# A change to a kernel

A Trainium2 kernel in raw Bass. Each change is traced through the code before it is run; then its result is given, and at the end why.

## The inputs

From the reference program:

~~~python
kernel_name = 'mk_seq_preln_d1_jaxref_r4_00af31'
~~~

The reference program's inputs, by name, type and shape:

~~~text
L0_attn_x: float32 [4, 2048, 256]
L0_attn_Wq: float32 [256, 256]
L0_attn_bq: float32 [256]
L0_attn_Wk: float32 [256, 256]
L0_attn_bk: float32 [256]
L0_attn_Wv: float32 [256, 256]
L0_attn_bv: float32 [256]
L0_attn_Wo: float32 [256, 256]
L0_attn_bo: float32 [256]
L0_ffn_W_r: float32 [256, 256]
L0_ffn_W_k: float32 [256, 256]
L0_ffn_W_v: float32 [256, 256]
L0_ffn_mu_r: float32 [256]
L0_ffn_mu_k: float32 [256]
~~~

## The kernel

This version passes the check below. Parts that the changes do not touch are left out, as marked.

~~~python
from contextlib import ExitStack
import concourse.bass as bass
from concourse import mybir
F32 = mybir.dt.float32
F16 = mybir.dt.float16
I32 = mybir.dt.int32
ALU = mybir.AluOpType
ACT = mybir.ActivationFunctionType
AX = mybir.AxisListType
P = 128
B, N, C, H = 4, 2048, 256, 16
D = C // H
KH = C // P
TB = 512
TT = TB // P
BLOCKS = B * N // TB
BPB = N // TB
G = 4
UNITS = B * H // G
QB = N // TB
ITS = UNITS * QB
CH = N // P
# ... lines 23 to 25 left out
SR = len(PAIRS) * D
MR = SR + PARTS
HALF = P // 2
GP = G // 2
QRING = 4
# ... lines 31 to 40 left out
DMA = 16
class Steps:
# ... lines 43 to 45 left out
    def start(self, eng):
        eng.sem_inc(self.sem, self.CREDIT * len(self.names))
    def done(self, ins):
        ins.then_inc(self.sem, 1)
    def done_alone(self, eng):
        eng.sem_inc(self.sem, 1)
    def value(self, block, name):
        return (block + self.CREDIT) * len(self.names) + self.names.index(name) + 1
    def wait(self, eng, block, name):
        eng.wait_ge(self.sem, self.value(block, name))
# ... lines 56 to 63 left out
class AttendInputs:
    K_INC, Q_INC, V_INC = DMA * LOADS, DMA * len(PAIRS) * 2, DMA
    def __init__(self, ctx, nc, q_d, k_d, kd_d, v_d):
# ... lines 67 to 69 left out
        self.qs = ctx.enter_context(nc.sbuf_tensor("a_qs", [P, QRING, GP * TB], F16))
# ... lines 71 to 89 left out
    def load_k(self, sp, piece):
        seq, kh, channels, buf, rows, pair = self.place_of(piece)
        self.rows_of_k(sp, self.ks[rows, buf, pair, :], self.k_d[seq, kh, :, channels, :], self.s_k)
    def load_kd(self, sp, piece):
        seq, kh, channels, buf, rows, pair = self.place_of(piece)
        self.rows_of_k(sp, self.kd[rows, buf, pair, :], self.kd_d[seq, kh, :, channels, TB:2 * TB], self.s_kd)
    def load_q(self, sp, it):
        seq, grp, qb = it // (G * QB), (it // QB) % G, it % QB
# ... lines 98 to 127 left out
    def first(self, sp, blk):
# ... lines 129 to 141 left out
            self.first_kd(sp, 2 * (n - 7) + 1)
class MixInputs:
    HH = H // KH
# ... lines 145 to 150 stand in the diff
        def sem(name):
            return ctx.enter_context(nc.semaphore(name))
        def two(name, shape):
# ... lines 154 to 159 left out
        self.w_sb = {n: sb(f"m_w{n}", [P, KH, C]) for n in "orkv"}
# ... lines 161 to 163 left out
        self.x_sb = two("x", [P, TT, C])
        self.num, self.rden, self.hT = (two(n, [P, KH, TB]) for n in ("num", "rden", "hT"))
        self.den, self.inv = sb("m_den", [P, B, self.W]), sb("m_inv", [P, B, self.W])
        self.o_sb = sb("a_o", [P, TB])
        self.ident = sb("m_ident", [P, P])
        self.rest = {n: sb(f"m_rest{n}", [P, KH]) for n in ("mk", "mr")}
        self.x_late = [sb(f"m_x{n}", [P, TT, C]) for n in range(2, 4)]
        self.xn, self.xT = two("xn", [P, TT, C]), two("xT", [P, KH, TB + 1])
# ... lines 172 to 174 left out
        self.gate, self.y = ([t[:, s, :, :] for s in range(2)] for t in (self.gates, self.ys))
        self.x1 = [self.whole[n // 2][:, n % 2 * 2:n % 2 * 2 + 2, :].rearrange("p a b -> p (a b)").rearrange(
            "p (t c) -> p t c", c=C) for n in range(4)] + [t[:, :, :] for t in self.x_late]
        self.mixed = {n: [self.split[s][:, i, :].rearrange("p (k t) -> p k t", k=KH) for s in range(2)]
                      for i, n in enumerate(("mk", "mr"))}
# ... lines 180 to 183 left out
        self.ln = Steps(sem("m_s_ln"), PAIR_STEPS[:-2 * TT] + ["offset"])
        self.an = Steps(sem("m_s_an"), [f"norm{t}" for t in range(TT)])
        self.pt = Steps(sem("m_s_pt"), ["turned0", "turned1"])
        self.at = Steps(sem("m_s_at"), ["xT0", "xT1"] + [f"{n}{k}" for n in ("mk", "mr") for k in range(KH)])
        self.vb = Steps(sem("m_s_vb"), ["prev"] + [f"{n}{k}" for n in ("mk", "mr") for k in range(KH)])
        self.gy = Steps(sem("m_s_gy"), ["y"])
        self.s_rest = sem("m_s_rest")
        self.s_w, self.s_gate, self.s_inv = sem("m_s_w"), sem("m_s_gate"), sem("m_s_inv")
        self.s_bo, self.s_bias = sem("m_s_bo"), sem("m_s_bias")
        self.s_den, self.s_rden = ([sem(f"m_s_{n}{seq}") for seq in range(B)] for n in ("den", "rden"))
        self.s_head, self.s_x = ([sem(f"m_s_{n}{s}") for s in range(2)] for n in ("head", "x"))
        self.s_num, self.s_oe = sem("a_s_out"), sem("a_s_oe")
        self.dx = Steps(sem("m_s_dx"), ["x10", "x11"])
# ... lines 197 to 199 left out
    def load_constants(self, sp):
        for n, src in self.weights.items():
            sp.dma_start(self.w_sb[n][:, :, :], src.rearrange("(k p) n -> p k n", p=P)).then_inc(self.s_w, DMA)
        for n, src in self.columns.items():
            sp.dma_start(self.col[n][:, :], src).then_inc(self.s_w, DMA)
        sp.dma_start(self.bo_sb[:, :], self.bo.rearrange("(o c) -> o c", o=1).to_broadcast([P, C])
                     ).then_inc(self.s_w, DMA)
# ... lines 207 to 217 stand in the diff
        s, seq, tok = blk % 2, blk // BPB, bass.ds((blk % BPB) * TB, TB)
        if blk >= 2:
            self.gf.wait(sp, blk - 2, "h1")
        for k in range(KH):
            heads = slice(k * self.HH, (k + 1) * self.HH)
            sp.dma_start(self.num[s][:, k, :], self.sums_d[seq, heads, 0:D, tok]).then_inc(self.s_head[s], DMA)
            sp.dma_start(self.rden[s][:, k, :], self.rden_d[seq, heads, tok].unsqueeze(1).to_broadcast(
                [self.HH, D, TB])).then_inc(self.s_head[s], DMA)
    def load_x(self, sp, blk):
        if blk >= 2:
            self.dx.wait(sp, blk - 2, "x11")
        sp.dma_start(self.x_sb[blk % 2][:, :, :], self.x_v[blk, :, :, :]).then_inc(self.s_x[blk % 2], DMA)
# ... lines 230 to 249 left out
    def project_bias(self, te, bank):
        te.wait_ge(self.s_bias, KH)
        for k in range(KH):
            mm = te.matmul(bank, self.bv_sb[:, k, :], self.w_sb["o"][:, k, :], start=(k == 0), stop=(k == KH - 1))
        mm.then_inc(self.s_bo, 1)
    def add_bias(self, dve, bank):
        dve.wait_ge(self.s_bo, 1)
        dve.tensor_tensor(self.bo_sb[:, :], self.bo_sb[:, :], bank, ALU.add).then_inc(self.s_bias, 1)
# ... lines 258 to 276 left out
        ve, half, root = (self.work[:, n, :] for n in range(3))
# ... lines 278 to 289 left out
    def newton(self, dve, pair):
        ve, root, sq, z, offset = (self.work[:, n, :] for n in (0, 2, 3, 4, 5))
        last = "seed"
        for n in range(3):
# ... lines 294 to 300 left out
            last = f"newton{n}c"
        self.ln.wait(dve, pair, last)
        self.ln.done(dve.scalar_tensor_tensor(out=offset, in0=self.mv[:, :, 0], scalar=-1.0, in1=root, op0=ALU.mult,
                                         op1=ALU.mult))
# ... lines 305 to 325 left out
    def first_turned(self, dve, blk, banks):
        s = blk % 2
        for k in range(KH):
            self.pt.wait(dve, blk, f"turned{k}")
            self.at.done(dve.tensor_copy(self.xT[s][:, k, 1:TB + 1], banks[k]))
        for n in ("mk", "mr"):
            for k in range(KH):
                self.at.wait(dve, blk, f"xT{k}")
                self.at.done(dve.tensor_scalar(self.mixed[n][s][:, k, :], self.xT[s][:, k, 1:TB + 1],
                                               self.col[n][:, k:k + 1], None, ALU.mult))
    def project(self, te, blk, t, bank):
        if t == 0:
            self.gf.wait(te, blk, "h1")
        for k in range(KH):
            mm = te.matmul(bank[:, (t % 2) * C:(t % 2 + 1) * C], self.hT[blk % 2][:, k, t * P:(t + 1) * P],
# ... lines 341 to 343 left out
    def turn(self, te, blk, banks):
        for t in range(TT):
            self.an.wait(te, blk, f"norm{t}")
            for h in range(KH):
                mm = te.transpose(banks[h][:, t * P:(t + 1) * P], self.xn[blk % 2][:, t, h * P:(h + 1) * P],
# ... lines 349 to 353 left out
    def free_ahead(self, te, n):
        if n == 2:
            te.wait_ge(self.s_bias, KH + 1)
        elif 2 < n < 7:
            self.dx.wait(te, (n - 3) // 2, f"x1{(n - 3) % 2}")
        elif 6 < n < 11:
            self.at.wait(te, (n - 7) // 2, f"xT{(n - 7) % 2}")
        elif n == 11:
            self.dx.wait(te, 2, "x10")
def stage_attend(ctx, nc, psum, x, wqT, wkT, wvT, bq, bk, q_d, k_d, kd_d, v_d, sums_d, inputs, ahead):
    LEAD = 3
    STEPS = ITS * CH
    SPAN = 8
    PERIODS = STEPS // SPAN
    FULL, LESS = 16, 14
    LARGER = (3, 13)
    COPY_AT = (1, 13)
    EXPS_BEFORE = (1, 12)
    COPIES = 2 * (PERIODS - LEAD)
    PACKS = FULL * LEAD + LESS * (PERIODS - LEAD)
    FILLS = 2 * SPAN + len(COPY_AT)
    PLAIN = [(t, kb) for t in range(TT) for kb in range(KB) if t % 2 == 0 or kb < 2]
    ST, O, RING, NRING = 0, 4, 5, 3
# ... lines 377 to 385 stand in the diff
        return ctx.enter_context(nc.sbuf_tensor(name, shape, dt))
    def sem(name):
        return ctx.enter_context(nc.semaphore(name))
    turner = ahead.ident
    w_sb = {n: sb(f"p_w{n}", [P, KH, C], F32) for n in "qkv"}
# ... lines 391 to 398 left out
    x_sb = [x_pair[:, 0, :, :], x_pair[:, 1, :, :]] + ahead.x_late
    xn, full, v_sb = ahead.xn, ahead.whole, ahead.v_sb
# ... lines 401 to 413 left out
    ln = Steps(sem("p_s_ln"), PAIR_STEPS[:-2 * TT] + ["offset"])
    an = Steps(sem("p_s_an"), [f"norm{t}" for t in range(TT)])
    pe = Steps(sem("p_s_pe"), [f"{n}{h}" for n, h in jobs] + ["v0", "v1"])
# ... lines 417 to 423 stand in the diff
                  [f"{s}_kd{h}" for h in range(KH) for s in ("apart", "part0", "part1")])
    x_v = x.rearrange("b (m t p) c -> (b m) p t c", p=P, t=TT)
# ... lines 426 to 452 left out
    def after(eng, sem, value):
        if value > 0:
            eng.wait_ge(sem, value)
# ... lines 456 to 464 left out
    def first_pack(period):
        return FULL * min(period, LEAD) + LESS * max(period - LEAD, 0)
# ... lines 467 to 473 left out
        elif k in LARGER:
# ... lines 475 to 493 left out
    def copy_unit(p):
        fill = FILLS * (p // 2) + COPY_AT[p % 2]
        return fill + turns_before(fill)
    def turn_unit(pit):
        fill = FILLS * (2 * pit - 1) + TURN_AT
# ... lines 499 to 514 left out
    def sync(sp):
        def load(blk):
            sp.dma_start(x_sb[blk % 4][:, :, :], x_v[blk, :, :, :]).then_inc(s_x[blk % 4], DMA)
        def store(blk):
            s, seq, tb = blk % 2, blk // BPB, blk % BPB
# ... lines 520 to 523 left out
            sp.dma_start(v_d[seq, :, bass.ds(tb * TT, TT), :], v_sb[s][:, :, :]).then_inc(s_wr[s], DMA)
# ... lines 525 to 540 left out
        def out(it):
            sp.wait_ge(s_oe, it + 1)
            seq, grp, qb = it // (G * QB), (it // QB) % G, it % QB
# ... lines 544 to 548 left out
        def body(it):
# ... lines 550 to 556 left out
            for n in now:
                inputs.load_v(sp, n)
            if it + QRING - 1 < ITS:
# ... lines 560 to 565 stand in the diff
            sp.wait_ge(s_q, Q_INC * min(it + QRING, ITS))
            out(it)
        sp.sem_inc(s_out, DMA)
# ... lines 569 to 571 left out
        for blk in range(2):
            load(blk)
        for n, src in (("q", wqT), ("k", wkT)):
            sp.dma_start(w_sb[n][:, :, :], src.rearrange("(k p) n -> p k n", p=P)).then_inc(s_w[n], DMA)
        for n, src in enumerate((bq, bk)):
            sp.dma_start(bias[:, n * KH:(n + 1) * KH], src).then_inc(s_w["b"], DMA)
        sp.dma_start(w_sb["v"][:, :, :], wvT.rearrange("(k p) n -> p k n", p=P)).then_inc(s_w["v"], DMA)
        for blk in range(2, 4):
# ... lines 580 to 588 stand in the diff
            if blk == QB:
                for s in range(2):
                    keys_stored(sp, QB - 2 + s)
# ... lines 592 to 594 left out
            if blk >= QB:
                inputs.first(sp, blk)
            store(blk)
        for blk in range(BLOCKS - 2, BLOCKS):
            stored(sp, blk)
        sp.wait_ge(inputs.s_unit, 4)
        for sem in (s_k, s_kd):
            sp.wait_ge(sem, K_INC * G)
# ... lines 603 to 609 stand in the diff
            if it == ITS - 4:
                ahead.store_inverse(sp, 0)
                sp.wait_ge(ahead.s_rden[0], DMA)
                for n in range(2):
                    ahead.load_heads(sp, n)
                for n in range(2):
                    ahead.load_x(sp, n)
# ... lines 617 to 626 stand in the diff
                    ahead.load_heads(sp, n)
                for n in range(4, 6):
                    ahead.load_x(sp, n)
            body(it)
    def gpsimd(pool):
# ... lines 632 to 638 left out
        def chain(pit):
            first = CHAIN * pit
            pool.wait_ge(s_ch, first + 1)
            pool.memset(mx[:, pit % 2, 1:G * TT:2, KB - 1:KB], LEAST).then_inc(s_ch, 1)
            pool.tensor_scalar(m[:, :], m[:, :], -1.0 / SHIFT_UNIT, None, ALU.mult).then_inc(s_ch, 1)
            pool.wait_ge(s_ch, first + 3)
# ... lines 645 to 649 left out
            pool.wait_ge(s_ch, first + 4)
# ... lines 651 to 667 left out
        for steps in (ahead.gf, ahead.gx, ahead.gy):
# ... lines 669 to 679 left out
        for blk in range(BLOCKS):
# ... lines 681 to 686 left out
        for pit in range(1, ITS):
# ... lines 688 to 690 left out
            if pit == ITS - 3:
                for n in range(2):
                    ahead.heads(pool, n)
            if pit % QB == 0:
                copy_v(pit // QB, range(CH // 2, CH))
# ... lines 696 to 708 stand in the diff
        def normalise_first():
            alone.wait(ac, 0, "offset")
            for t in range(2):
                an.done_alone(ac)
            for t in range(2, TT):
                an.done(ac.activation(xn[0][:, t, :], x_sb[0][:, t, :], ACT.Identity,
# ... lines 715 to 720 stand in the diff
            for h in range(KH):
                pt.wait(ac, blk, f"turned{h}")
                act.done(ac.copy(xnT[blk % 2][:, h, :], psum[:, TURNED + h, :]))
        def keep_v(blk, half):
            pe.wait(ac, blk, f"v{half}")
            av.done(ac.copy(v_sb[blk % 2][:, 2 * half:2 * half + 2, :].rearrange("p t c -> p (t c)"),
                            psum[:, VALUE, :]))
# ... lines 728 to 748 left out
        def exp(it, c, pair):
# ... lines 750 to 753 left out
            at = pair_of_banks(u)
# ... lines 755 to 757 left out
        def copy(p):
            u = copy_unit(p)
            at = pair_of_banks(u)
# ... lines 761 to 763 left out
            ac.activation(copied[:, :, :], psum[:, at:at + 2, :], ACT.Relu).then_inc(s_exp, 1)
# ... lines 765 to 770 left out
        an.start(ac)
        for n in range(2):
            ac.wait_ge(s_w["qk"[n]], DMA)
# ... lines 774 to 792 stand in the diff
                    period, e = (it * CH + c) // SPAN, c % SPAN * GP + pair
                    fill = fill_of(period, e)
                    if e in EXPS_BEFORE:
                        if turn_at(fill - 1) is not None:
                            keep_rows(turn_at(fill - 1))
                        if period < PERIODS - LEAD and (period, e) != (0, EXPS_BEFORE[0]):
# ... lines 799 to 806 left out
    def vector(dve):
        def of_block(pit):
            dve.wait_ge(s_mx, slot(first_pack(2 * (pit + 1)) - 1, 1) + 1)
            after(dve, s_ch, CHAIN * pit)
            dve.tensor_reduce(m[:, :], mx[:, pit % 2, :, :], AX.X, ALU.max).then_inc(s_ch, 1)
        def maxima(n):
# ... lines 813 to 819 left out
            for par in range(2):
                q, at = (par * GP + pair) * TT + t, slot(n, par)
                peak = mx[:, pit % 2, q, kb:kb + 1]
                if is_larger(n):
                    dve.wait_ge(s_sp, at + 1)
                    dve.tensor_tensor_reduce(out=copied[:, par, :], in0=psum[:, bank(at), :],
                                             in1=copied[:, par, :], scale=1.0, scalar=LEAST,
                                             op0=ALU.add, op1=ALU.max, accum_out=peak).then_inc(s_mx, 1)
                else:
                    dve.wait_ge(s_sp, at + 1)
                    dve.tensor_reduce(peak, psum[:, bank(at), :], AX.X, ALU.max).then_inc(s_mx, 1)
# ... lines 831 to 833 left out
        def bounds():
            dve.wait_ge(s_w["b"], DMA * 2)
            dve.tensor_tensor(bound[:, :], bias[:, :], bias[:, :], ALU.mult).then_inc(s_gain, 1)
            dve.wait_ge(s_gain, 1)
            dve.wait_ge(s_sum, 1)
            dve.scalar_tensor_tensor(out=bound[:, :], in0=psum[:, VALUE, 0:2 * KH], scalar=float(C),
                                     in1=bound[:, :], op0=ALU.mult, op1=ALU.add).then_inc(s_gain, 1)
            dve.wait_ge(s_gain, 2)
            dve.tensor_scalar(bound[:, :], bound[:, :], 1e-30, 1e30, ALU.max, ALU.min).then_inc(s_gain, 1)
        def gains():
# ... lines 844 to 846 left out
            dve.tensor_tensor(r, square, bound[:, KH:2 * KH], ALU.mult).then_inc(s_gain, 1)
# ... lines 848 to 853 left out
            dve.tensor_scalar(u.bitcast(I32), e.bitcast(I32), 1.0, None, ALU.add).then_inc(s_gain, 1)
# ... lines 855 to 866 left out
            dve.tensor_tensor(scaled[:, :], bias[:, :], gain[:, :], ALU.mult).then_inc(s_gain, 1)
        ve, half, y, y_squared, z, offset = (work[:, n, :] for n in range(6))
        def first_alone():
            ve, half, y, y_squared, z, offset = (first_work[:, n, :] for n in range(6))
# ... lines 871 to 873 left out
            alone.wait(dve, 0, f"meanvar{TT - 1}")
            alone.done(dve.tensor_scalar(ve, first_mv[:, :, 1], EPS, None, ALU.add))
            alone.wait(dve, 0, "eps")
            alone.done(dve.tensor_scalar(half.bitcast(I32), ve.bitcast(I32), 1, None, ALU.logical_shift_right))
            alone.wait(dve, 0, "shift")
            alone.done(dve.tensor_scalar(y.bitcast(I32), half.bitcast(I32), -1.0, RSQRT_SEED, ALU.mult, ALU.add))
            last = "seed"
            for n in range(3):
                alone.wait(dve, 0, last)
                alone.done(dve.tensor_tensor(y_squared, y, y, ALU.mult))
                alone.wait(dve, 0, f"newton{n}a")
                alone.done(dve.scalar_tensor_tensor(out=z, in0=y_squared, scalar=-0.5, in1=ve, op0=ALU.mult,
                                                    op1=ALU.mult))
                alone.wait(dve, 0, f"newton{n}b")
                alone.done(dve.scalar_tensor_tensor(out=y, in0=z, scalar=1.5, in1=y, op0=ALU.add, op1=ALU.mult))
                last = f"newton{n}c"
            alone.wait(dve, 0, last)
            alone.done(dve.scalar_tensor_tensor(out=offset, in0=first_mv[:, :, 0], scalar=-1.0, in1=y,
                                                op0=ALU.mult, op1=ALU.mult))
            alone.wait(dve, 0, "offset")
            for t in range(2):
                alone.done(dve.tensor_scalar(xn[0][:, t, :], x_sb[0][:, t, :], y[:, t:t + 1], offset[:, t:t + 1],
                                             ALU.mult, ALU.add))
# ... lines 897 to 902 stand in the diff
                ln.done(dve.bn_stats(stats[:, blk % 2 * TT + t, :], x_sb[blk % 4][:, t, :]))
        def means(pair):
            ln.wait(dve, pair, f"stats{2 * TT - 1}")
            ln.done_alone(dve)
            for t in range(2 * TT):
                ln.done(dve.bn_aggr(mv[:, t, :], stats[:, t, :]))
            ln.wait(dve, pair, f"meanvar{2 * TT - 1}")
            ln.done(dve.tensor_scalar(ve, mv[:, :, 1], EPS, None, ALU.add))
# ... lines 911 to 917 stand in the diff
            last = "seed"
            for n in range(3):
                ln.wait(dve, pair, last)
                ln.done(dve.tensor_tensor(y_squared, y, y, ALU.mult))
                ln.wait(dve, pair, f"newton{n}a")
                ln.done(dve.scalar_tensor_tensor(out=z, in0=y_squared, scalar=-0.5, in1=ve, op0=ALU.mult,
                                                 op1=ALU.mult))
                ln.wait(dve, pair, f"newton{n}b")
                ln.done(dve.scalar_tensor_tensor(out=y, in0=z, scalar=1.5, in1=y, op0=ALU.add, op1=ALU.mult))
                last = f"newton{n}c"
            ln.wait(dve, pair, last)
            ln.done(dve.scalar_tensor_tensor(out=offset, in0=mv[:, :, 0], scalar=-1.0, in1=y, op0=ALU.mult,
                                             op1=ALU.mult))
        def lead(blk, n):
            if lead_pack(blk, n) is not None:
                maxima(lead_pack(blk, n))
        for steps in (ahead.dx, ahead.ln, ahead.an, ahead.at, ahead.vb):
            steps.start(dve)
        ln.start(dve)
        alone.start(dve)
        statistics(0)
        first_alone()
        bounds()
        first_turned()
        gains()
# ... lines 943 to 975 stand in the diff
        ahead.newton(dve, 0)
        for blk in range(2):
            ahead.first_normalised(dve, blk)
        dve.wait_ge(ahead.s_rest, 2)
        for blk in range(2):
            ahead.first_turned(dve, blk, banks_ahead(4 + 2 * blk))
            ahead.shift(dve, blk)
        for blk in range(2, 4):
# ... lines 984 to 990 stand in the diff
            for par in range(2):
                row = par * HALF
                mm = te.matmul(psum[:, pair_of_banks(u) + par, :],
                               ks[row:row + MR, (it // QB) % 2, pair, c * P:(c + 1) * P],
                               qs[row:row + MR, it % QRING, pair * TB:(pair + 1) * TB], start=True, stop=True)
            mm.then_inc(s_st, 1)
        def differences(p):
            u = copy_unit(p)
            pit, pair, t, _ = tile_of(larger_pack(p))
            at = pair * TB + t * P
# ... lines 1001 to 1003 left out
            for par in range(2):
                row = par * HALF
                mm = te.matmul(psum[:, pair_of_banks(u) + par, :], qs[row:row + SR, pit % QRING, at:at + P],
                               kd[row:row + SR, (pit // QB) % 2, pair, :], start=True, stop=True)
            mm.then_inc(s_st, 1)
        def fill(n):
            period, k = divmod(n, FILLS)
            if period < PERIODS:
                e = k - sum(k > at for at in COPY_AT)
                step = SPAN * period + e // GP
                if k in COPY_AT:
                    p = 2 * period + COPY_AT.index(k)
                    if p < COPIES:
                        if p % 2 == 0:
                            loaded(larger_pack(p))
                        differences(p)
                else:
                    if step % CH == 0 and e == 0:
                        te.wait_ge(s_mr, M_INC * (step // CH + 1))
                    scores(step // CH, step % CH, e % GP)
        def peaks(n):
# ... lines 1025 to 1027 left out
            at = pair * TB + t * P
# ... lines 1029 to 1046 left out
        def turn_first():
            te.wait_ge(s_ch, CHAIN)
            av.wait(te, BLOCKS - 2, "v1")
# ... lines 1050 to 1057 left out
        def times_v(n, half=None):
# ... lines 1059 to 1070 left out
            at, width = (0, TB) if whole else (half * TB // 2, TB // 2)
            for g in range(G):
                mm = te.matmul(psum[32 * g:32 * g + 32, O, at:at + width], v_st[:, c, g, :],
                               p_sb[n % WEIGHTS][:, g, at:at + width], start=(c == 0),
                               stop=(c == CH - 1 and half != 0))
            if half != 0 or c == 0:
                mm.then_inc(s_pv, 1)
        def turned(blk):
            act.wait(te, blk - 1, "xnT1")
# ... lines 1080 to 1085 stand in the diff
                    mm = te.transpose(psum[:, TURNED + h, t * P:(t + 1) * P], xn[blk % 2][:, t, h * P:(h + 1) * P],
                                      turner[:, :])
                    if t == TT - 1:
                        pt.done(mm)
        def project(blk, j):
# ... lines 1091 to 1093 left out
            for k in range(KH):
                mm = te.matmul(psum[:, j % 2, :], w_sb[n][:, k, h * P:(h + 1) * P],
                               xnT[blk % 2][:, k, :], start=(k == 0), stop=(k == KH - 1))
            pe.done(mm)
        def value(blk, half):
            av.wait(te, blk if half else blk - 1, f"v{1 - half}")
            if (blk, half) == (0, 0):
                te.wait_ge(s_gain, 2)
                te.wait_ge(s_w["v"], DMA)
            if (blk, half) == (BLOCKS - 1, 0):
                te.wait_ge(s_row0, 1)
            for t in range(2 * half, 2 * half + 2):
                for k in range(KH):
                    mm = te.matmul(psum[:, VALUE, (t % 2) * C:(t % 2 + 1) * C],
                                   xnT[blk % 2][:, k, t * P:(t + 1) * P], w_sb["v"][:, k, :],
                                   start=(k == 0), stop=(k == KH - 1))
            pe.done(mm)
# ... lines 1111 to 1123 left out
        def lead(blk, n):
            if lead_pack(blk, n) is not None:
                peaks(lead_pack(blk, n))
        def last_fills(n, pair, until, last):
            first = max(fill_of(n // SPAN, n % SPAN * GP + pair) + 1, FILLS * (PERIODS - LEAD) + FILLS_AHEAD)
# ... lines 1129 to 1162 left out
        for blk in range(BLOCKS):
            act.wait(te, blk, "xnT1")
            if blk == 0:
                alone.wait(te, 0, "xnT1")
            project(blk, 0)
            lead(blk, 0)
            project(blk, 1)
            if blk == BLOCKS - 1:
                turn_first()
            project(blk, 2)
            lead(blk, 1)
            project(blk, 3)
# ... lines 1175 to 1180 stand in the diff
                av.wait(te, blk, f"part0_k{KH - 1}")
                for n in range(2):
                    fill(n)
# ... lines 1184 to 1191 stand in the diff
            fill(f + 4)
            times_v(c, 0)
            peaks(n + 3)
            fill(f + 5)
            times_v(c, 1)
            fill(f + 6)
# ... lines 1198 to 1234 left out
            fill(f + 20)
            peaks(n + 15)
            times_v(c + 7)
            fill(f + 21)
            peaks(n + 16)
        for n in range(SPAN * (PERIODS - LEAD), STEPS):
# ... lines 1241 to 1246 stand in the diff
    def sem(name):
        return ctx.enter_context(nc.semaphore(name))
    w_sb, col, x_sb, hT, ident = inputs.w_sb, inputs.col, inputs.x_sb, inputs.hT, inputs.ident
    x1, xn, xT, mixed = inputs.x1, inputs.xn, inputs.xT, inputs.mixed
    gate, y, work = inputs.gate, inputs.y, inputs.work
    s_out = [sem(f"m_s_out{s}") for s in range(2)]
    dx, pf, gf, gy = inputs.dx, inputs.pf, inputs.gf, inputs.gy
    ln, an, pt, at, vb = inputs.ln, inputs.an, inputs.pt, inputs.at, inputs.vb
    pk, pr = (Steps(sem(f"m_s_p{n}"), [n]) for n in "kr")
    pv = Steps(sem("m_s_pv"), ["half", "v"])
    s_last = sem("m_s_last")
    ab = Steps(sem("m_s_ab"), ["relu", "sq"])
    ag = Steps(sem("m_s_ag"), ["gate"])
    vy = Steps(sem("m_s_vy"), ["gated"])
    out_v = out.rearrange("b (m t p) c -> (b m) p t c", p=P, t=TT)
    OUT, TURNED, REC, KEY = 0, 2, 4, 6
    EARLY, LAST = inputs.EARLY, BLOCKS - 1
    def turned_at(blk):
        return OUT if blk == LAST else TURNED
# ... lines 1266 to 1272 stand in the diff
        return [x1[n % SUMS].rearrange("p t c -> p (t c)").rearrange("p (k t) -> p k t", k=KH)
                for n in (LAST - 5, LAST - 4)]
    def after(eng, sem, value):
        if value > 0:
            eng.wait_ge(sem, value)
# ... lines 1278 to 1281 left out
    def sync(sp):
# ... lines 1283 to 1285 left out
        def back_half(half):
            sp.wait_ge(s_last, half + 1)
            if half:
                sp.wait_ge(s_out[LAST % 2], DMA * (LAST // 2 + 1))
            sp.dma_start(out_v[LAST, :, 2 * half:2 * half + 2, :], y[LAST % 2][:, 2 * half:2 * half + 2, :]
                         ).then_inc(s_out[LAST % 2], DMA)
        sp.wait_ge(inputs.s_num, DMA * (OUTPUTS * ITS + 1))
        inputs.load_sums(sp, B - 1)
        for blk in range(6, 8):
            inputs.load_heads(sp, blk)
        inputs.store_inverse(sp, B - 1)
        for seq in range(2, B):
            sp.wait_ge(inputs.s_rden[seq], DMA)
        for blk in range(LAST):
# ... lines 1300 to 1304 left out
        sp.wait_ge(s_out[LAST % 2], DMA * (LAST // 2))
        for half in range(2):
            back_half(half)
        sp.wait_ge(s_out[LAST % 2], DMA * (LAST // 2 + 2))
        sp.wait_ge(s_out[1 - LAST % 2], DMA * (BLOCKS // 2))
    def gpsimd(pool):
        def finish(blk):
            vy.wait(pool, blk, "gated")
            gy.done(pool.tensor_tensor(y[blk % 2][:, :, :], y[blk % 2][:, :, :], x1[blk % SUMS][:, :, :], ALU.add))
        for blk in range(4, 6):
            inputs.heads(pool, blk)
            inputs.add_to_x(pool, blk)
        for blk in range(0, BLOCKS, 2):
            more = blk + 6 < BLOCKS
# ... lines 1319 to 1327 left out
    def scalar(ac):
        def normalise(blk):
            ln.wait(ac, blk // 2, "offset")
            if blk >= 2:
                pt.wait(ac, blk - 2, "turned1")
            for t in range(TT):
                at_t = blk % 2 * TT + t
                an.done(ac.activation(xn[blk % 2][:, t, :], x1[blk % SUMS][:, t, :], ACT.Identity,
                                      bias=work[:, 5, at_t:at_t + 1], scale=work[:, 2, at_t:at_t + 1]))
        def keep_turned(blk):
            s = blk % 2
            for k in range(KH):
                pt.wait(ac, blk, f"turned{k}")
                if blk >= 1:
                    vb.wait(ac, blk - 1, "prev")
                if blk >= 2:
                    vb.wait(ac, blk - 2, f"mr{KH - 1}")
                at.done(ac.copy(xT[s][:, k, 1:TB + 1], psum[:, turned_at(blk) + k, :]))
            for n in ("mk", "mr"):
                if blk >= 2:
                    (pk if n == "mk" else pr).wait(ac, blk - 2, n[1])
                for k in range(KH):
                    at.wait(ac, blk, f"xT{k}")
                    at.done(ac.activation(mixed[n][s][:, k, :], xT[s][:, k, 1:TB + 1], ACT.Copy,
                                          scale=col[n][:, k:k + 1]))
        def square(blk):
            kr, ka = squares_of(blk)
            pk.wait(ac, blk, "k")
            if blk == LAST:
                gy.wait(ac, LAST - 4, "y")
            ab.done(ac.activation(kr[:, :, :], psum[:, key_at(blk):key_at(blk) + 2, :], ACT.Relu))
            ab.wait(ac, blk, "relu")
            if 1 <= blk < LAST:
                pv.wait(ac, blk - 1, "v")
            ab.done(ac.activation(ka[:, :, :], kr[:, :, :], ACT.Square))
        def keep_gate(blk):
            pr.wait(ac, blk, "r")
            if blk >= 2:
                vy.wait(ac, blk - 2, "gated")
            ag.done(ac.activation(rows_of(gate[blk % 2]), banks(rec_at(blk)), ACT.Sigmoid))
        for steps in (ab, ag):
            steps.start(ac)
        for blk in range(0, BLOCKS, 2):
            more = blk + 2 < BLOCKS
# ... lines 1372 to 1384 left out
    def vector(dve):
        def residual(blk):
            inputs.residual(dve, blk, [psum[:, OUT + b, :] for b in range(2)])
        def gated(blk):
            s = blk % 2
            pv.wait(dve, blk, "v")
            ag.wait(dve, blk, "gate")
            after(dve, s_out[s], DMA * (blk // 2))
            vy.done(dve.tensor_tensor(rows_of(y[s]), banks(key_at(blk)), rows_of(gate[s]), ALU.mult))
        def last_half(half):
            s, at_t = LAST % 2, slice(2 * half, 2 * half + 2)
            pv.wait(dve, LAST, ("half", "v")[half])
            if half == 0:
                ag.wait(dve, LAST, "gate")
                dve.wait_ge(s_out[s], DMA * (LAST // 2))
            vy.done(dve.tensor_tensor(rows_of(y[s][:, at_t, :]), psum[:, key_at(LAST) + half, :],
                                      rows_of(gate[s][:, at_t, :]), ALU.mult))
            vy.wait(dve, LAST + half, "gated")
            dve.tensor_tensor(y[s][:, at_t, :], y[s][:, at_t, :], x1[LAST % SUMS][:, at_t, :], ALU.add
                              ).then_inc(s_last, 1)
        vy.start(dve)
        for blk in range(0, BLOCKS, 2):
            gated(blk)
# ... lines 1408 to 1414 stand in the diff
                gated(blk + 1)
            else:
                for half in range(2):
                    last_half(half)
            if blk + 4 < BLOCKS:
                residual(blk + 5)
            if blk + 2 < BLOCKS:
                inputs.shift(dve, blk + 3)
# ... lines 1423 to 1428 stand in the diff
                mm = te.matmul(psum[:, bank + t // 2, (t % 2) * C:(t % 2 + 1) * C],
                               lhsT[:, k, t * P:(t + 1) * P], w[:, k, :], start=(k == 0), stop=(k == KH - 1))
            return mm
        def proj(blk):
            dx.wait(te, blk - 1, "x11")
# ... lines 1434 to 1464 stand in the diff
            pr.done(mm)
        def value(blk):
            ab.wait(te, blk, "sq")
            for t in range(TT):
# ... lines 1469 to 1486 stand in the diff
            elif blk + 1 < LAST:
                turned(blk + 3)
            value(blk + 1)
# ... lines 1490 to 1496 stand in the diff
    k_d = dram("k_parts", (B, KH, PARTS, P, N), F16).ap()
    kd_d = dram("k_difference_parts", (B, KH, PARTS, P, N // 2), F16).ap()
    v_d = dram("v_rows", (B, P, CH, C), F32).ap()
    sums_d = dram("sums", (B, H, D + 1, N), F32).ap()
    rden_d = dram("inverse_denominators", (B, H, N), F32).ap()
    with ExitStack() as ctx:
        psum = ctx.enter_context(nc.psum_tensor("psum", [P, 8, TB], F32))
# ... lines 1504 to 1506 left out
        first = stage_attend(ctx, nc, psum, a["x"], a["wqT"], a["wkT"], a["wvT"], a["bq"], a["bk"], q_d, k_d, kd_d, v_d,
                             sums_d, attend_inputs, mix_inputs)
        last = stage_mix(ctx, nc, psum, mix_inputs, a["out"])
# ... lines 1510 to 1519 left out
        def _(ac):
            first[2](ac)
            last[2](ac)
        @block.vector
        def _(dve):
            first[3](dve)
# ... lines 1526 to 1532 stand in the diff
    import concourse.bacc as bacc
    import numpy as np
    from concourse.bass_utils import run_bass_kernel_spmd
    turned = {"wqT": L0_attn_Wq, "wkT": L0_attn_Wk, "wvT": L0_attn_Wv, "woT": L0_attn_Wo,
              "fwrT": L0_ffn_W_r, "fwkT": L0_ffn_W_k, "fwvT": L0_ffn_W_v}
    arrays = {n: np.ascontiguousarray(np.asarray(w).T) for n, w in turned.items()}
# ... lines 1539 to 1547 left out
~~~

## The check

Each version is built for the chip and then run in the instruction-level simulator with its race detector on. The run must end, and the outputs must be finite and agree with the reference within bounds. A version can fail by a data race, a semaphore race, a deadlock, NaN or inf, wrong values, a read of memory that it has not written, or a refusal by the build. The simulator fills memory that was never written with NaN and refuses most reads of bytes that still belong to an earlier tile.

## Change 1, to the kernel above

~~~diff
--- before.py
+++ after.py
@@ -145,6 +145,7 @@
     W = H * N // P
     NW = 4 + 3 + 1
     EARLY, FREE = 2, 3
+    SLICES = 8
     def __init__(self, ctx, nc, x, sums_d, rden_d, bv, woT, bo, wrT, wkT, wvT, mu_r, mu_k):
         def sb(name, shape):
             return ctx.enter_context(nc.sbuf_tensor(name, shape, F32))
@@ -207,11 +208,13 @@
     def load_sums(self, sp, seq):
         sp.dma_start(self.den[:, seq, :], self.sums_d[seq, :, D, :].rearrange("h (a w) -> h a w", w=self.W)
                      ).then_inc(self.s_den[seq], DMA)
-    def invert(self, dve, seq):
-        dve.wait_ge(self.s_den[seq], DMA)
-        dve.reciprocal(self.inv[:, seq, :], self.den[:, seq, :]).then_inc(self.s_inv, 1)
+    def invert(self, dve, seq, n):
+        if n == 0:
+            dve.wait_ge(self.s_den[seq], DMA)
+        at = bass.ds(n * (self.W // self.SLICES), self.W // self.SLICES)
+        dve.reciprocal(self.inv[:, seq, at], self.den[:, seq, at]).then_inc(self.s_inv, 1)
     def store_inverse(self, sp, seq):
-        sp.wait_ge(self.s_inv, seq + 1)
+        sp.wait_ge(self.s_inv, (seq + 1) * self.SLICES)
         sp.dma_start(self.rden_d[seq].rearrange("h (a w) -> (h a) w", w=self.W), self.inv[:, seq, :]
                      ).then_inc(self.s_rden[seq], DMA)
     def load_heads(self, sp, blk):
@@ -377,9 +380,10 @@
     WEIGHTS, COPIED = 3, 1
     TURNED, VALUE = 2, 4
     CHAIN = 5
-    WAKE, AWAKE = 38, 5
+    WAKE, AWAKE = 21, 3
     FILLS_AHEAD = 4
     TURN_AT = 7
+    APART = 5
     FIRST_LEAD = QB + 2
     LEADS = [4] + [5] * 8 + [4]
     def sb(name, shape, dt):
@@ -417,7 +421,8 @@
     pt = Steps(sem("p_s_pt"), ["turned0", "turned1"])
     act = Steps(sem("p_s_act"), ["xnT0", "xnT1"])
     alone = Steps(sem("p_s_alone"), [f"meanvar{t}" for t in range(TT)] + ["eps", "shift", "seed"] +
-                  [f"newton{n}{s}" for n in range(3) for s in "abc"] + ["offset", "norm0", "norm1", "xnT1"])
+                  [f"newton{n}{s}" for n in range(3) for s in "abc"] + ["offset", "norm0", "norm1", "xnT1"] +
+                  [f"{n}{t}" for n in ("second", "third") for t in range(TT)])
     first_mv, first_work = sb("p_mv0", [P, TT, 2], F32), sb("p_work0", [P, 6, TT], F32)
     av = Steps(sem("p_s_av"), [f"{s}{n}{h}" for n, h in jobs for s in ("full_", "part0_")] + ["v0", "v1"])
     least = Steps(sem("p_s_least"), [f"part1_{n}{h}" for n, h in jobs] +
@@ -560,6 +565,8 @@
                 inputs.load_q(sp, it + QRING - 1)
             if it + 1 < ITS:
                 rows(it + 1)
+            if it == ITS - 2:
+                ahead.load_x(sp, 2)
             sp.wait_ge(s_k, K_INC * pieces(it))
             sp.wait_ge(s_kd, K_INC * pieces(it))
             sp.wait_ge(s_v, V_INC * pieces(it))
@@ -580,9 +587,10 @@
             load(blk)
         for blk in range(BLOCKS):
             if blk + 4 < BLOCKS:
-                an.wait(sp, blk, f"norm{TT - 1}")
-                if blk == 0:
-                    alone.wait(sp, 0, "norm1")
+                if blk < 3:
+                    alone.wait(sp, 0, ("norm1", f"second{TT - 1}", f"third{TT - 1}")[blk])
+                if blk not in (1, 2):
+                    an.wait(sp, blk, f"norm{TT - 1}")
                 load(blk + 4)
             if blk == BLOCKS - 1:
                 rows(0)
@@ -603,7 +611,7 @@
         sp.wait_ge(s_v, V_INC * G)
         sp.wait_ge(s_q, Q_INC * (QRING - 1))
         for it in range(ITS):
-            if it == ITS - 6:
+            if it == ITS - 11:
                 ahead.load_constants(sp)
                 for seq in range(B - 1):
                     ahead.load_sums(sp, seq)
@@ -617,10 +625,9 @@
             if it == ITS - 3:
                 for n in range(2, 4):
                     ahead.load_heads(sp, n)
-            if it == ITS - 1:
-                ahead.load_x(sp, 2)
                 for seq in range(1, B - 1):
                     ahead.store_inverse(sp, seq)
+            if it == ITS - 1:
                 ahead.load_x(sp, 3)
                 sp.wait_ge(ahead.s_rden[1], DMA)
                 for n in range(4, 6):
@@ -696,13 +703,14 @@
         for n in range(4):
             if n >= 2:
                 ahead.heads(pool, n)
+            if n == 3:
+                ahead.at.wait(pool, 1, f"mr{KH - 1}")
             ahead.add_to_x(pool, n)
     def scalar(ac):
-        def normalise(blk):
+        def normalise(blk, half):
             ln.wait(ac, blk // 2, "offset")
-            if blk >= 2:
-                pt.wait(ac, blk - 2, "turned1")
-            for t in range(TT):
+            pt.wait(ac, blk - 2, "turned1")
+            for t in range(2 * half, 2 * half + 2):
                 at = blk % 2 * TT + t
                 an.done(ac.activation(xn[blk % 2][:, t, :], x_sb[blk % 4][:, t, :], ACT.Identity,
                                       bias=work[:, 5, at:at + 1], scale=work[:, 2, at:at + 1]))
@@ -715,6 +723,8 @@
                                       bias=first_work[:, 5, t:t + 1], scale=first_work[:, 2, t:t + 1]))
         def keep_first_turned():
             pt.wait(ac, 0, "turned0")
+            for t in range(2 * TT):
+                an.done_alone(ac)
             act.done(ac.copy(xnT[0][:, 0, :], psum[:, TURNED, :]))
             act.done_alone(ac)
         def keep_turned(blk):
@@ -774,19 +784,24 @@
             ac.activation(w_sq[:, n, :, :], w_sb["qk"[n]][:, :, :], ACT.Square).then_inc(s_sq, 1)
         normalise_first()
         keep_first_turned()
-        normalise(1)
         ac.wait_ge(s_gain, 13)
         for blk in range(BLOCKS):
             keep_projected(blk)
             keep_v(blk, 0)
+            if blk == 0:
+                keep_v(blk, 1)
+                keep_turned(blk + 1)
+                continue
             if blk + 1 < BLOCKS:
                 keep_turned(blk + 1)
             else:
                 exp(0, 0, 0)
                 copy(0)
+            if blk + 2 < BLOCKS:
+                normalise(blk + 2, 0)
             keep_v(blk, 1)
             if blk + 2 < BLOCKS:
-                normalise(blk + 2)
+                normalise(blk + 2, 1)
         for it in range(ITS):
             for c in range(CH):
                 for pair in range(GP):
@@ -897,6 +912,12 @@
         def first_turned():
             pt.wait(dve, 0, "turned1")
             alone.done(dve.tensor_copy(xnT[0][:, 1, :], psum[:, TURNED + 1, :]))
+        def normalised(blk):
+            ln.wait(dve, blk // 2, "offset")
+            for t in range(TT):
+                at = blk % 2 * TT + t
+                alone.done(dve.tensor_scalar(xn[blk % 2][:, t, :], x_sb[blk][:, t, :], y[:, at:at + 1],
+                                             offset[:, at:at + 1], ALU.mult, ALU.add))
         def statistics(blk):
             dve.wait_ge(s_x[blk % 4], DMA * (blk // 4 + 1))
             for t in range(TT):
@@ -911,7 +932,9 @@
             ln.wait(dve, pair, "eps")
             ln.done(dve.tensor_scalar(half.bitcast(I32), ve.bitcast(I32), 1, None, ALU.logical_shift_right))
             ln.wait(dve, pair, "shift")
-            if pair:
+            if pair == 1:
+                alone.wait(dve, 0, f"second{TT - 1}")
+            elif pair:
                 an.wait(dve, 2 * pair - 1, f"norm{TT - 1}")
             ln.done(dve.tensor_scalar(y.bitcast(I32), half.bitcast(I32), -1.0, RSQRT_SEED, ALU.mult, ALU.add))
         def newton(pair):
@@ -943,33 +966,37 @@
         statistics(1)
         means(0)
         newton(0)
+        normalised(1)
+        statistics(2)
+        statistics(3)
         for blk in range(0, BLOCKS, 2):
-            more = blk + 2 < BLOCKS
-            if more:
-                statistics(blk + 2)
             lead(blk, 0)
-            if more:
-                statistics(blk + 3)
-            lead(blk, 1)
-            lead(blk, 2)
-            if more:
+            if blk + 2 < BLOCKS:
                 means(blk // 2 + 1)
-            lead(blk, 3)
-            if more:
                 newton(blk // 2 + 1)
-            lead(blk, 4)
-            for at in range(5):
+            if blk == 0:
+                normalised(2)
+            for at in range(1, 5):
+                lead(blk, at)
+            lead(blk + 1, 0)
+            if blk + 4 < BLOCKS:
+                statistics(blk + 4)
+            lead(blk + 1, 1)
+            if blk + 4 < BLOCKS:
+                statistics(blk + 5)
+            for at in range(2, 5):
                 lead(blk + 1, at)
         for n in range(FULL * LEAD, PACKS):
-            if n == first_pack(PERIODS - 6):
+            if n == first_pack(PERIODS - 18):
                 ahead.spread_bias(dve)
+            if n == first_pack(PERIODS - 17):
                 ahead.shares_left(dve)
-                ahead.invert(dve, 0)
+            piece, left = divmod(n - first_pack(PERIODS - 16), APART)
+            if left == 0 and 0 <= piece < (B - 1) * ahead.SLICES:
+                ahead.invert(dve, piece // ahead.SLICES, piece % ahead.SLICES)
             maxima(n)
         of_block(ITS - 1)
         ahead.add_bias(dve, psum[:, ahead.bank_ahead(2), 0:C])
-        for seq in range(1, B - 1):
-            ahead.invert(dve, seq)
         for blk in range(2):
             ahead.residual(dve, blk, banks_ahead(2 * blk))
         ahead.means(dve, 0)
@@ -984,7 +1011,7 @@
             ahead.residual(dve, blk, banks_ahead(4 + 2 * blk))
         ahead.means(dve, 1)
         ahead.newton(dve, 1)
-    def tensor(te):
+    def tensor(te, beside_last):
         def scores(it, c, pair):
             u = unit(it * CH + c, pair)
             after(te, s_exp, u - 1)
@@ -1080,6 +1107,8 @@
             for t in range(TT):
                 if blk == 0 and t < 2:
                     alone.wait(te, 0, f"norm{t}")
+                elif blk in (1, 2):
+                    alone.wait(te, 0, f"{('second', 'third')[blk - 1]}{t}")
                 else:
                     an.wait(te, blk, f"norm{t}")
                 for h in range(KH):
@@ -1175,6 +1204,10 @@
             lead(blk, 2)
             value(blk, 0)
             lead(blk, 3)
+            if blk == 0:
+                value(blk, 1)
+                turned(blk + 1)
+                continue
             if blk + 1 < BLOCKS:
                 turned(blk + 1)
             else:
@@ -1184,8 +1217,8 @@
             value(blk, 1)
             lead(blk, 4)
         for n in range(2):
+            fill(2 + n)
             peaks(FULL * LEAD + n)
-            fill(2 + n)
         peaks(FULL * LEAD + 2)
         for p in range(PERIODS - LEAD):
             f, n, c = FILLS * p, FULL * LEAD + LESS * p, SPAN * p
@@ -1241,6 +1274,8 @@
             last_fills(n, 1, n + 1, 0)
             early(n - SPAN * (PERIODS - LEAD))
             last_fills(n + 1, 0, n + 1, 1)
+            if n == STEPS - 1:
+                beside_last(te)
             times_v(n)
     return sync, gpsimd, scalar, vector, tensor
 def stage_mix(ctx, nc, psum, inputs, out):
@@ -1266,7 +1301,7 @@
     def key_at(blk):
         return {LAST - 1: TURNED, LAST: OUT}.get(blk, KEY)
     def rec_at(blk):
-        return KEY if blk == LAST else REC
+        return {0: TURNED, LAST: KEY}.get(blk, REC)
     def squares_of(blk):
         if blk < LAST:
             return inputs.kr, inputs.ka
@@ -1408,7 +1443,8 @@
             if blk + 4 < BLOCKS:
                 residual(blk + 4)
             if blk == 0:
-                inputs.invert(dve, B - 1)
+                for n in range(inputs.SLICES):
+                    inputs.invert(dve, B - 1, n)
             if blk + 2 < BLOCKS:
                 inputs.shift(dve, blk + 2)
             if blk + 1 < LAST:
@@ -1423,6 +1459,22 @@
             if blk + 4 < BLOCKS:
                 inputs.means(dve, blk // 2 + 2)
                 inputs.newton(dve, blk // 2 + 2)
+    def key(te, blk):
+        vb.wait(te, blk, f"mk{KH - 1}")
+        if blk == 0:
+            dx.wait(te, 2 * EARLY - 1, "x11")
+        elif blk < LAST - 1:
+            vy.wait(te, blk - 1, "gated")
+        else:
+            at.wait(te, blk, "xT1")
+        for h in range(KH):
+            for k in range(KH):
+                mm = te.matmul(psum[:, key_at(blk) + h, :], w_sb["k"][:, k, h * P:(h + 1) * P],
+                               mixed["mk"][blk % 2][:, k, :], start=(k == 0), stop=(k == KH - 1))
+        pk.done(mm)
+    def first_key(te):
+        pk.start(te)
+        key(te, 0)
     def tensor(te):
         def by_token(bank, lhsT, w, t):
             for k in range(KH):
@@ -1434,31 +1486,20 @@
             for t in range(TT):
                 inputs.project(te, blk, t, psum[:, OUT + t // 2, :])
         def turned(blk):
+            if blk == 2:
+                ag.wait(te, 0, "gate")
             if blk < LAST:
                 at.wait(te, blk - 1, "xT1")
             else:
                 dx.wait(te, LAST, "x11")
             inputs.turn(te, blk, [psum[:, turned_at(blk) + h, :] for h in range(KH)])
-        def key(blk):
-            vb.wait(te, blk, f"mk{KH - 1}")
-            if blk == 0:
-                dx.wait(te, 2 * EARLY - 1, "x11")
-            elif blk < LAST - 1:
-                vy.wait(te, blk - 1, "gated")
-            else:
-                at.wait(te, blk, "xT1")
-            for h in range(KH):
-                for k in range(KH):
-                    mm = te.matmul(psum[:, key_at(blk) + h, :], w_sb["k"][:, k, h * P:(h + 1) * P],
-                                   mixed["mk"][blk % 2][:, k, :], start=(k == 0), stop=(k == KH - 1))
-            pk.done(mm)
         def receptance(blk):
             vb.wait(te, blk, f"mr{KH - 1}")
-            if blk == 0:
+            if blk == 1:
                 te.wait_ge(inputs.s_oe, ITS)
-            elif blk < LAST:
+            elif 1 < blk < LAST:
                 ag.wait(te, blk - 1, "gate")
-            else:
+            elif blk == LAST:
                 vy.wait(te, LAST - 2, "gated")
             for t in range(TT):
                 mm = by_token(rec_at(blk), mixed["mr"][blk % 2], w_sb["r"], t)
@@ -1469,18 +1510,19 @@
                 mm = by_token(key_at(blk), squares_of(blk)[1], w_sb["v"], t)
                 if t % 2:
                     pv.done(mm)
-        for steps in (pk, pr, pv):
+        for steps in (pr, pv):
             steps.start(te)
         for blk in range(0, BLOCKS, 2):
             more = blk + 4 < BLOCKS
-            key(blk)
+            if blk:
+                key(te, blk)
             receptance(blk)
             if blk + 1 == LAST:
-                key(blk + 1)
+                key(te, blk + 1)
             value(blk)
             receptance(blk + 1)
             if blk + 1 < LAST:
-                key(blk + 1)
+                key(te, blk + 1)
                 turned(blk + 2)
             if more:
                 proj(blk + 4)
@@ -1490,7 +1532,7 @@
             if more:
                 turned(blk + 3)
                 proj(blk + 5)
-    return sync, gpsimd, scalar, vector, tensor
+    return sync, gpsimd, scalar, vector, tensor, first_key
 def build(nc, a):
     dram = nc.dram_tensor
     q_d = dram("q_parts", (BLOCKS, KH, PARTS, P, TB), F16).ap()
@@ -1526,7 +1568,7 @@
             last[3](dve)
         @block.tensor
         def _(te):
-            first[4](te)
+            first[4](te, last[5])
             last[4](te)
 def kernel(L0_attn_x, L0_attn_Wq, L0_attn_bq, L0_attn_Wk, L0_attn_bk, L0_attn_Wv, L0_attn_bv,
            L0_attn_Wo, L0_attn_bo, L0_ffn_W_r, L0_ffn_W_k, L0_ffn_W_v, L0_ffn_mu_r, L0_ffn_mu_k):
~~~

### Trace

1. The hunks in order.
- `MixInputs`: new `SLICES = 8`; `invert` works on one slice of `inv`/`den`; `store_inverse` waits on `s_inv` for `(seq + 1) * SLICES`.
- `stage_attend` constants: `WAKE`, `AWAKE` smaller, `APART = 5`; `alone` gains 8 names.
- `sync`: `load_x(2)` moves into `body(ITS - 2)`; the waits before `load(blk + 4)` change for blocks 1 and 2; constants and sums load at `ITS - 11`; `store_inverse(1..2)` at `ITS - 3`.
- `gpsimd`: a wait on `ahead.at` before `add_to_x(3)`.
- `scalar`: `normalise` split in halves and used only from block 3; 8 lone `an` increments; block 0 reordered.
- `vector`: `normalised(1)`, `normalised(2)`; statistics earlier; inversion in pieces among the maxima.
- `tensor`: `alone` waits for blocks 1 and 2; block 0 reordered; `fill(2 + n)` before `peaks`; `beside_last` before the last `times_v`.
- `stage_mix`: `rec_at(0)` is banks 2,3; `key` hoisted; waits in `turned(2)` and `receptance` changed; 8 inversion slices for `B - 1`.

2. Inversion counts. `W = 16*2048/128 = 256`, slices of 32 columns, 8 cover 256. Three sequences give 24 increments, the last 8 give 32. `store_inverse(0)` waits for 8, (1) for 16, (2) for 24, (3) for 32. PERIODS is 128, so `first_pack(112) = 48 + 14*109 = 1574`; pieces fall at 1574 to 1574+115 = 1689, below PACKS = 1798. Floor division keeps earlier `n` negative, so excluded. Closed.

3. Are the sums in DRAM before `load_sums(0..2)` at it 53? Sequence 2 is its 32 to 47. `out(52)` waited for `s_oe >= 53`; `o_sb` is one buffer, so its writer for it 52 must have waited for earlier stores. The writer's lines are left out. The load still sits five iterations after the last needed store.

4. Can that timing hang? The vector engine waits for constants at pack `first_pack(110)`, which the tensor engine feeds in period 106; the loads are issued after `out(52)`, whose values end in period 105. `s_den[0]` is met at pack 1574, tensor period 108. At it 60 the sync queue wants `s_inv >= 8`, pack 1609, period 114, which needs queries of it 57, loaded long before. At it 61 it wants 24, pack 1689, pack period 120, it 60, loaded by `body(57)`. No cycle.

5. Does `load_x(2)` in `body(62)` block anything it needs? It waits for `dx` block 0 `x11`, from `residual(0)`. That needs heads and x of block 0 (issued at it 60), and the tensor engine's early work from period 125. `rows(63)` is issued before it, so the `s_mr` wait of step 1008 is not held up. The O evacuation of it 62 needs only `out(61)`. `out(62)` follows, then `load_x(3)`. No cycle.

6. `an` accounting. Block 0 gives 4. `keep_first_turned` adds `2 * TT = 8` for blocks 1 and 2, after `pt.wait(ac, 0, "turned0")`; that transpose consumed all four tiles, so the real block 0 increments have landed. The next real user is `normalise(3, 0)`, from loop block 1 since block 0 does `continue`. Counts agree: block 3 starts after 12. Every remaining `an.wait` is for block 0 or at least 3: sync skips (1, 2), tensor uses `alone`, and pair 1 waits for `second3`.

7. `alone` order on the vector engine: `norm0`, `norm1`, `xnT1` (`first_turned`), `second0..3`, `third0..3`. This equals the name list. `second` starts after `newton(0)`, `third` after `newton(1)`.

8. Buffers of `normalised`. Block 1 writes `xn[1]`, never used before. Block 2 writes `xn[0]`; are the transposes of block 0 finished? `pt.wait(dve, 0, "turned1")` stands in `first_turned`, and `turned1` is the last transpose. Block 3 on scalar waits for `pt` block 1, so `xn[1]` is free. `x_sb[1]` is reloaded after `second3`, `x_sb[2]` after `third3`. Columns: block 1 uses 4..7, block 2 uses 0..3 of pair 1. Sound.

9. Statistics. `statistics(2)`, `(3)` overwrite `stats` after `means(0)` waited for its last `meanvar`. Trip blk=0: `means(1)`, `newton(1)`, then statistics 4 and 5. Trip blk=2: `means(2)`. blk=10: 14, 15; blk=12: `means(7)`. The `ln` order holds. Seed of pair 2 overwrites `y`: block 3 is guarded by `an`, block 2's reads are older instructions on the same FIFO engine, with later `ln` increments waited for.

10. Can scalar and vector wait on each other? For even e, `normalise(e+2, 0)` needs `newton(e/2+1)`, which needs only `lead(e, 0)` and `an` of e+1, issued by scalar at e-1. `statistics(e+3)` at `lead(e-1, 1)` needs the load behind `an` of e-1, issued by scalar at e-3. No cycle; leads start at block 6 anyway.

11. Tensor block 0: `value(0, 1)` then `turned(1)`; scalar matches with `keep_v(0, 1)` then `keep_turned(1)`. Bank 3 of block 0 is read by vector; `alone.wait(te, 0, "xnT1")` precedes `project(0, 0)`. The dropped `lead(0, 4)` is empty before FIRST_LEAD = 6.

12. `fill(2)`, `fill(3)` before `peaks`: score banks are 0..3 and peaks use 5..7. `s_exp` up to 2 comes from `exp(0,0,0)` and `copy(0)`, issued by scalar in block 15. Neither fill index is a copy. No dependence on the peaks. The uses of `WAKE`/`AWAKE` are left out.

13. `beside_last`: `key(te, 0)` writes banks 6,7 before `times_v(1023)`. It waits for `dx` block 3 `x11`. `free_ahead` shows a ring of three banks 5..7 over n = 0..11; `residual(3)` is its last reader. All early work is issued before, since `early` precedes it at n = 1023. Does `residual(3)` need the last `times_v`? It needs `add_to_x(3)`: `load_x(3)` at the top of it 63, after `s_oe >= 63` only, and `at` block 1 `mr1`, from `first_turned(1)`, which precedes `residual(2)` and does not need x of block 3. `project(3)` needs `heads(3)`, which pool does before the new wait. No cycle.

14. `pk` now rises before the last `times_v`: may scalar write `kr` too soon if it shares memory with attend data? `square(0)` comes after scalar's whole attend part. The O evacuation lines are left out, but the printed end of the vector engine holds none and GpSimd cannot read PSUM (the Trainium skill, PSUM page), leaving scalar, which must wait for `s_pv`. Ordered. `pk.start` runs once; `tensor` now starts only `pr, pv`.

15. `receptance(0)` to banks 2,3 with no `s_oe` wait. Their last readers are scalar's exps of the final scores; `times_v(1023)` consumes those weights for both pairs, so the tensor engine has observed them. Bank 4 is touched first by `receptance(1)`, which waits for `s_oe >= ITS`. Bank 5 was freed by the `dx` wait. `turned(2)` rewrites 2,3 after `ag.wait(te, 0, "gate")`; the gate needs `pr(0)`, issued earlier. `receptance(2)` waits for gate 1. The PSUM page counts collisions per bank and quadrant; no bank has two engines on it here.

16. The riskiest new access is the block 0 gate product in banks 2,3, closed by the exps behind the last `times_v` and by the new `ag` wait. Next is `load_x(2)`, closed by step 5. Nothing printed leads to a fault; what remains is in lines left out. The forecast is a pass.

Verdict before the run: it passes the check (chance of passing: 86 in 100).

### Result

The version passed the check. It also gave the right result on a Trainium2 chip.

## Why change 1 passed

A near version failed with a semaphore race:

~~~text
SemaphoreRace: PE (I-19673) waits for semaphore $154 p_s_an >= 11, which can be met by Activation (I-3707) (incremented it to 9), Activation (I-3708) (incremented it to 10), Activation (I-3709) (incremented it to 11) and also by Activation (I-3707) (incremented it to 9), Activation (I-3708) (incremented it to 10), Activation (I-3711) (incremented it to 13), Activation (I-3712) (incremented it to 14), Activation (I-3713) (incremented it to 15), Activation (I-3714) (incremented it to 16), Activation (I-3715) (incremented it to 17), Activation (I-3716) (incremented it to 18), Activation (I-3717) (incremented it to 19), Activation (I-3718) (incremented it to 20): on hardware the wait may pass af [cut]
~~~

From that version to this one:

~~~diff
--- before.py
+++ after.py
@@ -722,8 +722,8 @@
                 an.done(ac.activation(xn[0][:, t, :], x_sb[0][:, t, :], ACT.Identity,
                                       bias=first_work[:, 5, t:t + 1], scale=first_work[:, 2, t:t + 1]))
+        def keep_first_turned():
+            pt.wait(ac, 0, "turned0")
             for t in range(2 * TT):
                 an.done_alone(ac)
-        def keep_first_turned():
-            pt.wait(ac, 0, "turned0")
             act.done(ac.copy(xnT[0][:, 0, :], psum[:, TURNED, :]))
             act.done_alone(ac)
~~~

The easiest place to break is the `an` count on ScalarE. Blocks 1 and 2 are now normalised by VectorE under `alone`, so `for t in range(2 * TT): an.done_alone(ac)` supplies eight bare increments to keep the count.

`done_alone` is `eng.sem_inc`, tied to no activation. The PSUM page says a sequencer-only instruction waits only for earlier ones to be dispatched, so it can fire while an activation is still running.

The passing order puts `pt.wait(ac, 0, "turned0")` first. The tensor engine signals `turned0` only at `t == TT - 1`, after `an.wait` for `norm2` and `norm3`. Both activations have then completed, and both PE waits have been met by them.

The near version issued the eight increments straight after the activations. The message fits: two bare increments reach 9 and 10, I-3709 reaches 11. The alternative set leaves out I-3709 and uses I-3711 to I-3718, counted 13 to 20. These are likely the eight bare increments, as the message names no lines. PE could then transpose tile 2 of `xn[0]` before it is written. The rule for increments of equal size, as these are, is that one which a wait did not count must be ordered after that wait or after the increments that it counted; here the bare increments were ordered after neither. The near version on a chip: not run.

The trace in hindsight. The forecast was right. Step 6 decided it: it placed the eight increments after `turned0` and saw that this transpose had consumed all four tiles. Step 16 ranked other accesses as riskier.

Checked against the code, one clause is false. Step 13 says that `load_x(3)` comes after `s_oe >= 63` only, but `load_x` also waits for `dx` block 1 `x11`, and `load_x(2)` ahead of it in the queue waits for `dx` block 0 `x11`. Both come from residuals that precede `residual(3)` on VectorE, so the conclusion of no cycle stands. The counts hold: 1574, 1689 and 1798 packs, 24 then 32 inversions, 12 `an` increments before block 3.

Steps 3, 12, 14 and 15 rest partly on left-out lines: the writer of `o_sb`, the unit-to-bank map, the evacuation of the O bank. The pass settles those doubts for the simulator, and the chip run gave the right result.

To carry over. When bare semaphore increments replace ones carried by instructions moved to another engine, and a wait could be met by them in place of earlier real increments, check that they are issued only after a wait or an explicit drain showing that the earlier real increments have landed, or after a wait showing that the waits on them have been met.
